# Graph attention layer and filtered message layer with scattered node updates

A Trainium2 kernel in raw Bass, and a series of changes to it. Each change is traced through the code, then its result is given.

The kernel runs two passes over a graph, with one instruction block per engine and explicit semaphores between them. In the node pass, `G` groups of up to 512 rows pass through four slots: SP loads them, Pool adds the bias, PE transposes and multiplies, ACT and DVE normalise, and SP stores `on`. From group `LEAD` on, the same loops also carry `B` blocks of up to 256 edges for the attention scores, whose softmax follows by chunks. The edge pass then walks the blocks again: DVE scans the weighted values and messages, PE applies `ff`, `mix` and `aggregate`, and Pool scatters the finished rows into `out`. Buffers that live at different times share bytes, because stacks such as `last_pass` are closed before later buffers are allocated.

## The inputs

The reference program's inputs, by name, type and shape:

~~~text
x: float32 [50000, 256]
src: int32 [12500]
dst: int32 [12500]
edge_attr_64: float32 [12500, 64]
edge_weight: float32 [12500]
node_type_100: int32 [50000]
L0_gnn_W_qkv: float32 [768, 256]
L0_gnn_b_qkv: float32 [768]
L0_gnn_W_ff: float32 [256, 256]
L0_gnn_b_ff: float32 [256]
L1_gnn_embed_table: float32 [100, 256]
L1_gnn_W_dist: float32 [64, 256]
L1_gnn_b_dist: float32 [256]
L1_gnn_W_comb: float32 [512, 256]
L1_gnn_b_comb: float32 [256]
~~~

## The kernel

This version passes the check below. Parts that the changes do not touch are left out, as marked.

~~~python
from contextlib import ExitStack
import concourse.bass as bass
from concourse import mybir
import numpy as np
P = 128
ALU = mybir.AluOpType
ACT = mybir.ActivationFunctionType
AX = mybir.AxisListType
F32 = mybir.dt.float32
BF16 = mybir.dt.bfloat16
I32 = mybir.dt.int32
F32R = mybir.dt.float32r
EPS = 1e-5
FAR = 1.0e30
SKIP = float(1 << 20)
CUTOFF = 5.0
def after(eng, sem, count):
    if count > 0:
        eng.wait_ge(sem, count)
def build(nc, x, src, dst, attr, weight, ntype, w_qkv, b_qkv, w_ff, b_ff, table, w_dist, b_dist, w_comb, b_comb, out):
    N, D = x.shape
    E, RBF = attr.shape
    SPECIES = table.shape[0]
    DC = D // P
    HD = 32
    HPC = P // HD
    SCALE = float(1.0 / np.sqrt(HD))
    ROWS = 4
    STEP = P * ROWS
    SLOTS = 4
    G = -(-N // STEP)
    REST = N - (G - 1) * STEP
    REST_J = 3
    REST_P = REST // REST_J
    assert REST_P * REST_J == REST and REST_P % 16 == 0 and REST_P <= P and G % 2 == 0
    EB = 2 * P
    B = -(-E // EB)
    T = 2 * B
    FULL_T, REST_E = divmod(E, P)
    TL = 7
    NCH = T // TL
    CH = TL * P
    H8 = D // HD
    RC = NCH * H8
    assert NCH * TL == T and RC <= P
    CHUNKS = 10
    CHUNK = E // CHUNKS
    assert CHUNK * CHUNKS == E
    assert T == FULL_T + 1 and B % 2 == 1 and T <= P
    LEAD = 9
    AFTER = LEAD + B
    ctx = ExitStack()
    def sb(name, shape, dt=F32):
        return ctx.enter_context(nc.sbuf_tensor(name, shape, dt))
    def sem(name):
        return ctx.enter_context(nc.semaphore(name))
    def sems(name):
        return [sem(f"{name}{i}") for i in range(2)]
    ps = ctx.enter_context(nc.psum_tensor("ps", [P, 8, 512], F32))
    def bank(k):
        return ps[:, k, :].rearrange("p (c n) -> p c n", c=2)
    ident = sb("ident", [P, P])
# ... lines 63 to 75 left out
    bff_col = sb("bff_col", [P, DC])
    bqkv = sb("bqkv", [P, 3 * DC])
    raw = ExitStack()
    w_raw = raw.enter_context(nc.sbuf_tensor("w_raw", [P, 3 * DC + DC, D], F32))
    raw.close()
    z_lo = sb("z_lo", [P, 2, DC, ROWS * P], F32R)
    wff = sb("wff", [P, DC, D])
    wd = sb("wd", [RBF + 1, D])
    tab = sb("tab", [SPECIES, D])
    tab2 = sb("tab2", [SPECIES, 2, D], F32R)
    rows_i = sb("rows_i", [T, 3, P], I32)
    rows_f = sb("rows_f", [T, 4, P])
    cols = sb("cols", [P, 4, T])
# ... lines 89 to 105 left out
    zT = whole.enter_context(nc.sbuf_tensor("zT", [P, 2, DC, ROWS * P], F32))
    whole.close()
    z_hi = sb("z_hi", [P, 2, DC, ROWS * P], F32R)
    mix_hi, mix_lo = (sb(n, [P, DC, D], F32R) for n in ("mix_hi", "mix_lo"))
    stat = sb("stat", [P, SLOTS, ROWS, 6])
    mv = sb("mv", [P, SLOTS, ROWS, 2])
    sd1 = sb("sd1", [P, SLOTS, ROWS])
    r1 = sb("r1", [P, SLOTS, ROWS])
    yn = sb("yn", [P, SLOTS, ROWS * D])
    junk = sb("junk", [P, ROWS, D])
    ss = sb("ss", [P, SLOTS, ROWS])
    sd2 = sb("sd2", [P, SLOTS, ROWS])
    r2 = sb("r2", [P, SLOTS, ROWS])
    on = sb("on", [P, SLOTS, ROWS * D])
    flags = sb("flags", [RC, 3])
    row4 = sb("row4", [1, 3, RC])
# ... lines 122 to 131 left out
    def so(name, shape, dt=F32):
        return sorting.enter_context(nc.sbuf_tensor(name, shape, dt))
# ... lines 134 to 146 left out
    def sx(name, shape, dt=F32):
        return softmax.enter_context(nc.sbuf_tensor(name, shape, dt))
# ... lines 149 to 152 left out
    def lp(name, shape, dt=F32):
        return last_pass.enter_context(nc.sbuf_tensor(name, shape, dt))
# ... lines 155 to 163 left out
    t2 = lp("t2", [P, 2, D])
    ye, oe = (lp(n, [P, 2, 2, D]) for n in ("ye", "oe"))
    ejunk = lp("ejunk", [P, 2, D])
    last_pass.close()
    xs, xd = (sb(n, [P, 2, 2, D]) for n in ("xs", "xd"))
    xs_hi, xs_lo, xd_hi, xd_lo = (sb(n, [P, 2, EB], F32R) for n in ("xs_hi", "xs_lo", "xd_hi", "xd_lo"))
    xdT, vT = (sb(n, [P, 2, 2, EB]) for n in ("xdT", "vT"))
    qr, kr = (sb(n, [P, 2, EB]) for n in ("qr", "kr"))
    prod = sb("prod", [P, 2 * D])
    rest = sb("rest", [P, 13 * D])
    s_w = sem("weights_landed")
    s_rows = sem("edge_rows_landed")
    s_pad = sem("pads_set")
# ... lines 177 to 267 left out
    STEPS = ("flag0", "flag1", "flags", "running_maximum", "chunk_maximum", "flag_rows", "link0", "link1", "link2", "links", "far_links",
# ... lines 269 to 290 left out
    e_wdp = sem("filter_product")
    e_msg = sem("messages_ready")
    e_agg = sem("aggregate_ready")
    e_ffp = sem("ff_product")
    e_z = sem("edge_z_ready")
    e_zp = sem("edge_z_transposed")
    e_st = sem("edge_stats")
    e_mv = sem("edge_moments")
    e_s1 = sem("edge_std1")
    e_r1 = sem("edge_rstd1")
    e_mixp = sem("mix_product")
    e_aggp = sem("aggregate_product")
    e_t2 = sem("aggregate_term_copied")
# ... lines 304 to 308 left out
    src_o = nc.dram_tensor("src_o", [E], I32).ap()
    dst_o = nc.dram_tensor("dst_o", [E], I32).ap()
    weight_o = nc.dram_tensor("weight_o", [E], F32).ap()
    attr_o = nc.dram_tensor("attr_o", [E, RBF], F32).ap()
    type_rows = nc.dram_tensor("type_rows", [T * P], F32).ap()
    xd_o = nc.dram_tensor("xd_o", [B, P, 2 * EB], F32).ap()
    v_o = nc.dram_tensor("v_o", [B, P, 2 * EB], F32).ap()
    a_o = nc.dram_tensor("a_o", [H8, T * P], F32).ap()
    same_o = nc.dram_tensor("same_o", [T * P], F32).ap()
# ... lines 318 to 323 left out
    ntype_rows = ntype.rearrange("(n a) -> n a", a=1)
    def inside(g):
        return 0 <= g < G
    def size(g):
        return (REST_P, REST_J) if g == G - 1 else (P, ROWS)
    def half(g, j):
        return 2 + (2 * g + j // 2) % 3
    def split(g):
        return 2 if g == G - 1 else 3
    def within(b):
        return 0 <= b < B
    def in_parts(g):
        return within(g - LEAD)
    def lows(g):
        return DC * min(max(g - LEAD, 0), B)
    def flat(a):
        return a.rearrange("p c n -> p (c n)")
    def own(eng, passed):
        eng.sem_inc(passed, 1)
    A, AB, C = 5, slice(5, 7), 7
    @block.sync
    def _(sp):
        with nc.allow_non_contiguous_dma(reason="bias columns, once"):
            sp.dma_start(wc[:], w_comb.rearrange("(c p) n -> p c n", p=P)).then_inc(s_w1, 16)
            sp.dma_start(bc[:], b_comb.rearrange("(a n) -> a n", a=1).to_broadcast([P, D])).then_inc(s_w1, 16)
            sp.dma_start(bff_row[:], b_ff.rearrange("(a n) -> a n", a=1).to_broadcast([P, D])).then_inc(s_w1, 16)
            sp.dma_start(bff_col[:], b_ff.rearrange("(c p) -> p c", p=P)).then_inc(s_w1, 16)
            sp.dma_start(xin[:, 0, :], x_steps[0]).then_inc(n_x[0], 16)
# ... lines 352 to 360 left out
            for to, a in ((src_o, src), (dst_o, dst), (weight_o, weight)):
                sp.dma_start(to.rearrange("(a n) -> a n", n=CHUNK // 2), a.rearrange("(a n) -> a n", n=CHUNK // 2)).then_inc(o_copied, 16)
        def load(g):
            q = g % SLOTS
            sp.wait_ge(n_z, g - SLOTS + 1)
            sp.wait_ge(n_tp, 2 * (g - SLOTS + 1))
            if size(g) == (P, ROWS):
                sp.dma_start(xin[:, q, :], x_steps[g]).then_inc(n_x[q], 16)
            else:
                sp.dma_start(xin[0:REST_P, q, 0:REST_J * D], x_rest).then_inc(n_x[q], 16)
        def store(g):
            q = g % SLOTS
            sp.wait_ge(n_od, g + 1)
            sp.wait_ge(n_oa, g + 1)
            if size(g) == (P, ROWS):
                sp.dma_start(o_steps[g], on[:, q, :]).then_inc(n_out[q], 16)
            else:
                sp.dma_start(o_rest, on[0:REST_P, q, 0:REST_J * D]).then_inc(n_out[q], 16)
        def edge_rows(k, a):
            n = a.shape[0]
            full = n // P
            to = rows_f if k == 3 else rows_i
            sp.dma_start(to[0:full, k, :], a[0:full * P].rearrange("(t p) -> t p", p=P)).then_inc(s_rows, 16)
            sp.dma_start(to[full:full + 1, k, 0:n - full * P], a[full * P:n].rearrange("(t p) -> t p", t=1)).then_inc(s_rows, 16)
# ... lines 385 to 393 left out
        def attributes():
            with sp.If(sp.value_load(unsorted[0:1, 0:1], min_val=0, max_val=E) < 2):
                sp.dma_start(attr_o, attr).then_inc(o_attr, 16)
        def row(a, lo, hi):
            return a[lo:hi].rearrange("(a n) -> a n", a=1)
        def chunk_load(t):
            if t == 0:
                sp.wait_ge(c_pad, 2)
                sp.dma_start(dch[0:H8, 1:CH + 2], row(dst_o, 0, CH + 1).to_broadcast([H8, CH + 1])).then_inc(c_dst, 16)
            elif t < NCH - 1:
                sp.dma_start(dch[H8 * t:H8 * (t + 1), :], row(dst_o, CH * t - 1, CH * (t + 1) + 1).to_broadcast([H8, CH + 2])).then_inc(c_dst, 16)
            else:
                n = E - (NCH - 1) * CH + 1
                sp.dma_start(dch[RC - H8:RC, 0:n], row(dst_o, E - n, E).to_broadcast([H8, n])).then_inc(c_dst, 16)
        def keep_values(b):
            par = b % 2
            sp.wait_ge(e_v, 2 * (b + 1))
            sp.dma_start(v_o[b], flat(vT[:, par])).then_inc(e_vo[par], 16)
        def keep_receivers(b):
            par = b % 2
            sp.wait_ge(e_xdc, b + 1)
            sp.dma_start(xd_o[b], flat(xdT[:, par])).then_inc(e_xdo[par], 16)
        def same_store(t):
            sp.wait_ge(c_mask, 1)
            sp.dma_start(row(same_o, CH * t, CH * (t + 1)), same_c[H8 * t:H8 * t + 1, :]).then_inc(c_same, 16)
        type_blocks = type_rows.rearrange("(b n) -> b n", n=EB)
        def type_load(n):
            par = n % 2
            after(sp, e_hot, n - 1)
            sp.dma_start(tybc[:, par, :], type_blocks[n:n + 1, :].to_broadcast([P, EB])).then_inc(e_tb[par], 16)
        def attribute_load(n):
            par = n % 2
            after(sp, e_atc, 3 * (n - 1))
            if n == B - 1:
                sp.dma_start(at[:, par, 0, :], attr_o[EB * n:EB * n + P, :]).then_inc(e_at[par], 16)
                sp.dma_start(at[0:REST_E, par, 1, :], attr_o[EB * n + P:E, :]).then_inc(e_at[par], 16)
            else:
                sp.dma_start(at[:, par, :, :], attr_blocks[n]).then_inc(e_at[par], 16)
        def value_load(n):
            par = n % 2
            after(sp, e_ev, n - 1)
            sp.dma_start(flat(v2[:, par]), v_o[n]).then_inc(l_ev[par], 16)
        def attention_load(n):
            par = n % 2
            after(sp, e_ev, n - 1)
            for q in range(HPC):
                sp.dma_start(abc[q * HD:(q + 1) * HD, par],
                             a_o[q:H8:HPC, EB * n:EB * (n + 1)].rearrange("(a c) n -> a c n", a=1).to_broadcast([HD, DC, EB])).then_inc(l_ev[par], 16)
        def same_load(n):
            par = n % 2
            after(sp, e_agg, 2 * (n - 1))
            sp.dma_start(sbc[:, par, :], row(same_o, EB * n, EB * (n + 1)).to_broadcast([P, EB])).then_inc(l_s[par], 16)
        def receiver_load(n):
            par = n % 2
            after(sp, e_z, 2 * (n - 1))
            sp.dma_start(flat(xd2[:, par]), xd_o[n]).then_inc(l_x[par], 16)
# ... lines 450 to 514 left out
    def _(pool):
# ... lines 516 to 528 left out
        def move(t, e0):
            own(pool, s_pool_passed)
            for to, a in ((m_rank, rank_i), (m_src, s_src), (m_dst, s_dst), (m_wgt, s_wgt)):
                pool.tensor_copy(to[:], a[:, t:t + 1] if isinstance(t, int) else a[:, bass.ds(t, 1)]).then_inc(q_col, 1)
            pool.dma_start(m_attr[:], attr[e0:e0 + P, :] if isinstance(t, int) else attr[bass.ds(e0, P), :]).then_inc(q_attr, 16)
            pool.wait_ge(q_col, 4 * (t + 1))
            own(pool, s_pool_passed)
            pool.wait_ge(q_attr, 16 * (t + 1))
            own(pool, s_pool_passed)
            for to, a in ((src_o.rearrange("(n a) -> n a", a=1), m_src), (dst_o.rearrange("(n a) -> n a", a=1), m_dst),
                          (weight_o.rearrange("(n a) -> n a", a=1), m_wgt), (attr_o, m_attr)):
                pool.indirect_dma_start(to, bass.IndirectOffsetOnAxis(m_rank[:], 0), a[:], None,
                                        bounds_check=E - 1, oob_is_err=False).then_inc(q_out, 16)
            pool.wait_ge(q_out, 64 * (t + 1))
        pool.wait_ge(o_flag, 1)
        with pool.If(pool.value_load(unsorted[0:1, 0:1], min_val=0, max_val=E) > 1):
# ... lines 545 to 547 left out
            with nc.allow_non_contiguous_dma(reason="only where the receivers aren't in order"):
                for to, a in ((s_dst, dst), (s_src, src), (s_wgt, weight)):
                    pool.dma_start(to[:, 0:T - 1], a[0:(T - 1) * P].rearrange("(t p) -> p t", p=P)).then_inc(q_cols, 16)
                    pool.dma_start(to[:, T - 1:T], a[E - P:E].rearrange("(p a) -> p a", a=1)).then_inc(q_cols, 16)
            pool.wait_ge(q_base, 4)
            pool.dma_start(dst_chunk[:], dst[0:CHUNK].rearrange("(a n) -> a n", a=1).to_broadcast([P, CHUNK])).then_inc(q_chunk, 16)
            with pool.Fori(1, CHUNKS) as c:
                pool.wait_ge(q_used, c)
                own(pool, s_pool_passed)
                pool.dma_start(dst_chunk[:], dst[bass.ds(c * CHUNK, CHUNK)].rearrange("(a n) -> a n", a=1).to_broadcast([P, CHUNK])).then_inc(q_chunk, 16)
            pool.wait_ge(q_rank, 1)
            pool.wait_ge(o_copied, 16 * 3)
# ... lines 560 to 564 left out
        def z_add(g):
            q = g % SLOTS
            np_, nj = size(g)
            pool.wait_ge(n_x[q], 16 * (g // SLOTS + 1))
            after(pool, n_st, g - 1)
            z = zin[0:np_, g % 2, 0:nj * D].rearrange("p (j d) -> p j d", j=nj)
            xx = xin[0:np_, q, 0:nj * D].rearrange("p (j d) -> p j d", j=nj)
            bb = bff_row[0:np_, :].rearrange("p (a d) -> p a d", a=1).to_broadcast([np_, nj, D])
            pool.tensor_tensor(z, xx, bb, ALU.add).then_inc(n_z, 1)
        def type_gather(t):
            pool.indirect_dma_start(ty[:, t, :], None, ntype_rows, bass.IndirectOffsetOnAxis(src_i[:, t:t + 1], 0)).then_inc(n_ty, 16)
        def gathers(n):
            par = n % 2
            after(pool, e_xdp, n - 1)
            for t in range(2):
                pool.indirect_dma_start(xd[:, par, t, :], None, x, bass.IndirectOffsetOnAxis(idx[:, n, 2 + t:3 + t], 0)).then_inc(e_g[par], 16)
            after(pool, e_xsp, n - 1)
            for t in range(2):
                pool.indirect_dma_start(xs[:, par, t, :], None, x, bass.IndirectOffsetOnAxis(idx[:, n, t:t + 1], 0)).then_inc(e_g[par], 16)
        def weigh(n):
            par = n % 2
            pool.wait_ge(l_ev[par], 80 * (n // 2 + 1))
            after(pool, e_num, 2 * (n - 1))
            after(pool, e_z, 2 * (n - 1))
            pool.tensor_tensor(ev[:, par], abc[:, par], v2[:, par], ALU.mult).then_inc(e_ev, 1)
        def scatter(n):
            par = n % 2
            pool.wait_ge(e_oe, 2 * (n + 1))
            for t in range(2):
                pool.indirect_dma_start(out, bass.IndirectOffsetOnAxis(idx[:, n, 4 + t:5 + t], 0), oe[:, par, t, :], None,
                                        bounds_check=N - 1, oob_is_err=False).then_inc(e_sc[par], 16)
        pool.iota(lane_i[:], [[0, 1]], base=0, channel_multiplier=1).then_inc(s_lane, 1)
        pool.wait_ge(s_w1, 16 * 4)
# ... lines 598 to 636 left out
        for i in range(-1, B + 4):
            if i == 4:
                for q in range(SLOTS):
                    pool.wait_ge(n_out[q], 16 * len(range(q, G, SLOTS)))
            if within(i - 4):
                scatter(i - 4)
            if within(i + 1):
                weigh(i + 1)
        for par in range(2):
            pool.wait_ge(e_sc[par], 32 * len(range(par, B, 2)))
    @block.tensor
    def _(pe):
        mm = pe.matmul
        pe.wait_ge(s_id, 1)
        pe.wait_ge(s_wchain, 7)
# ... lines 652 to 686 left out
        def edge_columns():
            pe.wait_ge(s_ef, 1)
            for k in range(4):
                last = pe.transpose(ps[:, C, k * T:(k + 1) * T], rows_f[:, k, :], ident[0:T, 0:T])
            last.then_inc(s_ep, 1)
        def weight_transposes(k):
            pe.wait_ge(s_w, 16 * 7)
            after(pe, s_wtc, 3 * k)
            after(pe, s_wlo, 2 * k)
            for r in range(4 * DC):
                pe.transpose(ps[:, A + r // 4, (r % 4) * P:(r % 4 + 1) * P], w_raw[:, r, k * P:(k + 1) * P], ident[:]).then_inc(s_wtp, 1)
        def columns(n):
            par = n % 2
            pe.wait_ge(e_g[par], 64 * (n // 2 + 1))
            after(pe, e_prod, n)
            for c in range(DC):
                for t in range(2):
                    last = pe.transpose(bank(A)[:, c, t * P:(t + 1) * P], xd[:, par, t, c * P:(c + 1) * P], ident[:])
            last.then_inc(e_xdp, 1)
            after(pe, e_v, 2 * n)
            for c in range(DC):
                for t in range(2):
                    last = pe.transpose(bank(A + 1)[:, c, t * P:(t + 1) * P], xs[:, par, t, c * P:(c + 1) * P], ident[:])
            last.then_inc(e_xsp, 1)
        def edge_product(to, hi, lo, o):
            for t in range(2):
                e = t * P
# ... lines 714 to 719 left out
        def q_product(b):
            pe.wait_ge(e_xdh, b + 1)
            pe.wait_ge(e_xdl, b + 1)
            after(pe, e_q, b)
            edge_product(bank(C), xd_hi, xd_lo, 0).then_inc(e_qp, 1)
        def k_product(b):
            pe.wait_ge(e_xsh, b + 1)
            pe.wait_ge(e_xsl, b + 1)
            pe.wait_ge(e_xdc, b + 1)
            edge_product(bank(A), xs_hi, xs_lo, D).then_inc(e_kp, 1)
        def v_product(b):
            to = bank(A + 1)
# ... lines 732 to 738 left out
        def score_chunks():
            pe.wait_ge(e_att, B)
            pe.wait_ge(e_prod, B)
            pe.wait_ge(e_v, 2 * B)
            for g in range(TL):
                last = pe.transpose(ps[0:RC, A + g // 4, (g % 4) * P:(g % 4 + 1) * P], att[:, g * RC:(g + 1) * RC], ident[:])
            last.then_inc(c_att, 1)
# ... lines 746 to 755 left out
        def carry_columns(n):
            pe.wait_ge(c_step, step["sum_carries" if n else "maximum_carries"])
            for k in range(2):
                last = mm(ps[0:RC, C, 3 * P + k:3 * P + k + 1], cr[0:1, k, :], one_col[0:1, :], start=True, stop=True)
            last.then_inc(c_colp, 1)
        def type_transposes():
            pe.wait_ge(n_tf, 1)
            pe.wait_ge(c_step, step["difference"])
            pe.transpose(ps[0:T, A, 0:P], tyf[:], ident[:]).then_inc(s_tyt, 1)
        FF, ZP, MIX, AGG, AT, EMB, WD = (0, 1), 2, 3, 4, 5, 6, 7
        def ff(n):
            par = n % 2
            pe.wait_ge(e_num, 2 * (n + 1))
            after(pe, e_z, 2 * (n - 1))
            for c in range(2):
                for k in range(DC):
                    last = mm(bank(FF[par])[:, c, :], wff[:, k, c * P:(c + 1) * P], num[:, par, k, :], start=k == 0, stop=k == DC - 1)
            last.then_inc(e_ffp, 1)
        def z_rows(n):
            par = n % 2
            pe.wait_ge(e_z, 2 * (n + 1))
            after(pe, e_st, n)
            for t in range(2):
                for c in range(DC):
                    last = pe.transpose(bank(ZP)[:, t, c * P:(c + 1) * P], zeT[:, par, c, t * P:(t + 1) * P], ident[:])
            last.then_inc(e_zp, 1)
        def rows_product(to, cols_of, weights, bias):
            for t in range(2):
                if bias:
                    mm(to[:, t, :], ones_r[:], b_rows[:, 2, :], start=True, stop=False)
                for k in range(DC):
                    last = mm(to[:, t, :], cols_of[:, k, t * P:(t + 1) * P], weights[:, k, :], start=k == 0 and not bias, stop=k == DC - 1)
            return last
        def mix(n):
            after(pe, e_y, 2 * n)
            rows_product(bank(MIX), zeT[:, n % 2], w_mix, False).then_inc(e_mixp, 1)
        def aggregate(n):
            pe.wait_ge(e_agg, 2 * (n + 1))
            after(pe, e_t2, n)
            rows_product(bank(AGG), agg[:, n % 3], wc[:, DC:2 * DC, :], True).then_inc(e_aggp, 1)
        def attribute_columns(n):
            pe.wait_ge(e_atc, 3 * (n + 1))
            after(pe, e_atT, n)
            for t in range(2):
                last = pe.transpose(ps[0:RBF + 1, AT, t * P:(t + 1) * P], atc[:, t, :], ident[:])
            last.then_inc(e_atp, 1)
        def embedding(n):
            pe.wait_ge(e_hot, n + 1)
            after(pe, e_emb, n)
            for c in range(2):
                for k in range(2):
                    last = mm(bank(EMB)[:, c, :], tab2[:, k, c * P:(c + 1) * P], hot[0:SPECIES, :], start=k == 0, stop=k == 1)
            last.then_inc(e_embp, 1)
        def filters(n):
            pe.wait_ge(e_atT, n + 1)
            after(pe, e_msg, n)
            for c in range(2):
                last = mm(bank(WD)[:, c, :], wd[:, c * P:(c + 1) * P], atT[:], start=True, stop=True)
            last.then_inc(e_wdp, 1)
# ... lines 815 to 817 left out
        pe.wait_ge(s_hs, 5)
        mm(ps[0:1, 4, 0:1], descents[:], one_col[0:T, :], start=True, stop=True).then_inc(o_sum, 1)
        pe.wait_ge(s_wready, 2)
        pe.wait_ge(o_flag, 1)
        for g in range(G):
# ... lines 823 to 833 left out
            if g == AFTER + 18:
                carry_columns(1)
            if g == AFTER + 33:
                type_transposes()
            if b == 0:
                pe.wait_ge(s_wtc, 6)
                pe.wait_ge(s_wlo, 4)
                pe.wait_ge(s_brow, 2)
            if within(b):
                columns(b)
            z_product(g, 0)
            if inside(g + 1):
                x_transposes(g + 1)
# ... lines 847 to 860 left out
        for i in range(-1, B + 2):
            if within(i + 1):
                attribute_columns(i + 1)
            if i == 1:
                pe.wait_ge(n_tc, 2 * G)
                pe.wait_ge(n_yy, 2 * G)
            if within(i - 1):
                ff(i - 1)
# ... lines 869 to 878 left out
    def _(act):
        def zT_copy(g):
            for c in range(DC):
                act.wait_ge(n_tp, 2 * g + c + 1)
                after(act, n_y, 2 * (g - 1))
                to = z_hi if in_parts(g) else zT
                act.activation(to[:, g % 2, c, :], ps[:, c, :], ACT.Identity, bias=bff_col[:, c:c + 1]).then_inc(n_tc, 1)
        def std1(g):
            q = g % SLOTS
            np_, nj = size(g)
            act.wait_ge(n_mv, g + 1)
            after(act, n_r1, g - SLOTS + 1)
            act.activation(sd1[0:np_, q, 0:nj], mv[0:np_, q, 0:nj, 1], ACT.Sqrt, bias=eps_col[0:np_, :]).then_inc(n_s1, 1)
        def squares(g):
            q = g % SLOTS
            np_, nj = size(g)
            after(act, n_s2, g)
            for j in range(nj):
                if j % 2 == 0:
                    act.wait_ge(n_yy, 2 * g + j // 2 + 1)
                last = act.activation(junk[0:np_, j, :], yn[0:np_, q, j * D:(j + 1) * D], ACT.Square,
                                      scale=float(D ** -0.5), accum_out=ss[0:np_, q, j:j + 1])
            last.then_inc(n_ss, 1)
            act.wait_ge(n_ss, g + 1)
            after(act, n_r2, g - SLOTS + 1)
            act.activation(sd2[0:np_, q, 0:nj], ss[0:np_, q, 0:nj], ACT.Sqrt, bias=eps_col[0:np_, :]).then_inc(n_s2, 1)
        def final(g):
            q = g % SLOTS
            np_, nj = size(g)
            act.wait_ge(n_r2, g + 1)
            after(act, n_out[q], 16 * (g // SLOTS))
            for j in range(split(g)):
                last = act.activation(on[0:np_, q, j * D:(j + 1) * D], yn[0:np_, q, j * D:(j + 1) * D], ACT.Copy,
                                      scale=r2[0:np_, q, j:j + 1])
            last.then_inc(n_oa, 1)
        def weight_copies(k):
            act.wait_ge(s_wtp, 8 * k + 4)
            act.activation(w_hi[:, k, 0:2 * D], ps[:, A, :], ACT.Copy).then_inc(s_wtc, 1)
            act.wait_ge(s_wtp, 8 * k + 8)
            act.activation(w_hi[:, k, 2 * D:3 * D], ps[:, A + 1, 0:D], ACT.Copy).then_inc(s_wtc, 1)
            act.activation(wff[:, k, :], ps[:, A + 1, D:2 * D], ACT.Copy).then_inc(s_wtc, 1)
        def parts(n):
            par = n % 2
            act.wait_ge(e_xdp, n + 1)
            after(act, e_qp, n)
            act.activation(flat(xd_hi), ps[:, A, :], ACT.Copy).then_inc(e_xdh, 1)
            after(act, e_xdo[par], 16 * (n // 2))
            act.activation(flat(xdT[:, par]), ps[:, A, :], ACT.Copy).then_inc(e_xdc, 1)
            act.wait_ge(e_xsp, n + 1)
            after(act, e_vp, n)
            act.activation(flat(xs_hi), ps[:, A + 1, :], ACT.Copy).then_inc(e_xsh, 1)
        def q_copy(b):
            act.wait_ge(e_qp, b + 1)
            after(act, e_prod, b)
            act.activation(flat(qr), ps[:, C, :], ACT.Copy).then_inc(e_q, 1)
        def v_copy(b):
            par = b % 2
            act.wait_ge(e_vp, b + 1)
            after(act, e_vo[par], 16 * (b // 2))
            for c in range(2):
                act.activation(vT[:, par, c, :], bank(A + 1)[:, c, :], ACT.Identity, bias=bqkv[:, 4 + c:5 + c]).then_inc(e_v, 1)
        def scaled(n):
            par = n % 2
            act.wait_ge(e_at[par], 16 * (n // 2 + (2 if n == B - 1 else 1)))
            after(act, e_atp, n)
            for t in range(2):
                act.activation(atc[:, t, 0:RBF], at[:, par, t, :], ACT.Copy, scale=cut[:, n, t:t + 1]).then_inc(e_atc, 1)
            act.activation(atc[:, :, RBF], cut[:, n, 0:2], ACT.Copy).then_inc(e_atc, 1)
        def attribute_copy(n):
            act.wait_ge(e_atp, n + 1)
            after(act, e_wdp, n)
            act.activation(atT[:], ps[0:RBF + 1, 5, 0:EB], ACT.Copy).then_inc(e_atT, 1)
        def embedding_copy(n):
            act.wait_ge(e_embp, n + 1)
            after(act, e_msg, n)
            act.activation(flat(emb), ps[:, 6, :], ACT.Copy).then_inc(e_emb, 1)
        def edge_std1(n):
            act.wait_ge(e_mv, 2 * (n + 1))
            after(act, e_r1, n)
            act.activation(esd1[:], emv[:, :, 1], ACT.Sqrt, bias=eps_col[:]).then_inc(e_s1, 1)
        def agg_term(n):
            act.wait_ge(e_aggp, n + 1)
            after(act, e_y, 2 * n)
            act.activation(flat(t2), ps[:, 4, :], ACT.Copy).then_inc(e_t2, 1)
        def edge_squares(n):
            par = n % 2
            act.wait_ge(e_y, 2 * (n + 1))
# ... lines 966 to 972 left out
        def edge_final(n):
            par = n % 2
            act.wait_ge(e_r2, n + 1)
            after(act, e_sc[par], 32 * (n // 2))
            for t in range(2):
                act.activation(oe[:, par, t, :], ye[:, par, t, :], ACT.Copy, scale=er2[:, t:t + 1]).then_inc(e_oe, 1)
        act.wait_ge(s_w1, 16 * 4)
        zT_copy(0)
        std1(0)
        for g in range(G):
            b = g - LEAD
            if inside(g + 1):
                std1(g + 1)
            if within(b):
                parts(b)
            if inside(g - 1):
                squares(g - 1)
            if inside(g + 1):
                zT_copy(g + 1)
            if inside(g - 2):
                final(g - 2)
            if g == 5:
                act.wait_ge(s_echain, 7)
                act.activation(ct[:, 3, :], ct[:, 2, :], ACT.Sin, bias=half_pi[:], scale=-float(np.pi) / CUTOFF).then_inc(s_sin, 1)
            if g == 6 or g == 7:
                weight_copies(g - 6)
            if g == 3:
                act.wait_ge(s_wready, 2)
                for k in range(DC):
                    act.activation(mix_hi[:, k, :], w_mix[:, k, :], ACT.Copy).then_inc(s_mix, 1)
            if within(b):
                q_copy(b)
                v_copy(b)
            if g == AFTER + 13:
                act.wait_ge(c_step, step["difference"])
                act.activation(ex_c[:], run_c[:], ACT.Exp, scale=SCALE).then_inc(c_ex, 1)
            if g == AFTER + 33:
                act.wait_ge(s_tyt, 1)
                act.activation(ty_rows[:], ps[0:T, A, 0:P], ACT.Copy).then_inc(s_tyc, 1)
        squares(G - 1)
        final(G - 2)
        final(G - 1)
        act.wait_ge(c_out, 16)
        act.wait_ge(c_same, 16 * NCH)
        scaled(0)
        for i in range(-1, B + 3):
            if within(i + 1):
                attribute_copy(i + 1)
            if within(i + 2):
                scaled(i + 2)
            if within(i - 3):
                edge_final(i - 3)
            if within(i - 2):
                edge_std1(i - 2)
                agg_term(i - 2)
            if within(i + 1):
                embedding_copy(i + 1)
            if within(i - 2):
                edge_squares(i - 2)
    @block.vector
    def _(dve):
# ... lines 1034 to 1050 left out
        for c in range(2 * DC):
            dve.tensor_scalar(wc[:, c, :], wc[:, c, :], wc_mean[:, c:c + 1], None, ALU.subtract).then_inc(s_wchain, 1)
        dve.tensor_scalar(bc[:], bc[:], bc_mean[:], None, ALU.subtract).then_inc(s_wchain, 1)
        dve.wait_ge(s_wchain, 7)
        dve.wait_ge(o_rows, 16 * 4)
# ... lines 1056 to 1059 left out
        for c in range(DC):
            dve.tensor_tensor(w_mix[:, c, :], wc[:, c, :], ps[:, 3, 0:D], ALU.subtract).then_inc(s_wready, 1)
        dve.wait_ge(o_sum, 1)
        dve.tensor_copy(unsorted[:], ps[0:1, 4, 0:1]).then_inc(o_flag, 1)
# ... lines 1064 to 1101 left out
        def pairs(a):
            return a.rearrange("p (b t) -> p b t", t=2)
        def edge_floats():
            dve.wait_ge(s_rows, 16 * 8)
            dve.tensor_copy(rows_f[:, 0:3, :], rows_i[:]).then_inc(s_ef, 1)
# ... lines 1107 to 1136 left out
        def stats(g):
            np_, nj = size(g)
            dve.wait_ge(n_z, g + 1)
            after(dve, n_mv, g - SLOTS + 1)
            for j in range(nj):
                last = dve.bn_stats(stat[0:np_, g % SLOTS, j, :], zin[0:np_, g % 2, j * D:(j + 1) * D])
            last.then_inc(n_st, 1)
        def moments(g):
            q = g % SLOTS
            np_, nj = size(g)
            dve.wait_ge(n_st, g + 1)
            after(dve, n_s1, g - SLOTS + 1)
            for j in range(nj):
                last = dve.bn_aggr(mv[0:np_, q, j, :], stat[0:np_, q, j, :])
            last.then_inc(n_mv, 1)
        def rstd1(g):
            q = g % SLOTS
            np_, nj = size(g)
            dve.wait_ge(n_s1, g + 1)
            after(dve, n_yy, 2 * (g - SLOTS + 1))
            dve.reciprocal(r1[0:np_, q, 0:nj], sd1[0:np_, q, 0:nj]).then_inc(n_r1, 1)
# ... lines 1158 to 1169 left out
        def rstd2(g):
            q = g % SLOTS
            np_, nj = size(g)
            dve.wait_ge(n_s2, g + 1)
            after(dve, n_od, g - SLOTS + 1)
            after(dve, n_oa, g - SLOTS + 1)
            dve.reciprocal(r2[0:np_, q, 0:nj], sd2[0:np_, q, 0:nj]).then_inc(n_r2, 1)
        def final(g):
            q = g % SLOTS
            np_, nj = size(g)
            dve.wait_ge(n_r2, g + 1)
            after(dve, n_out[q], 16 * (g // SLOTS))
            for j in range(split(g), nj):
                last = dve.tensor_scalar(on[0:np_, q, j * D:(j + 1) * D], yn[0:np_, q, j * D:(j + 1) * D],
                                         r2[0:np_, q, j:j + 1], None, ALU.mult)
            last.then_inc(n_od, 1)
        def receiver_low(n):
            dve.wait_ge(e_xdc, n + 1)
            dve.wait_ge(e_xdh, n + 1)
            after(dve, e_qp, n)
            dve.tensor_tensor(xd_lo[:], xdT[:, n % 2], xd_hi[:], ALU.subtract).then_inc(e_xdl, 1)
        def source_low(n):
            dve.wait_ge(e_xsh, n + 1)
            after(dve, e_vp, n)
            dve.tensor_tensor(xs_lo[:], bank(A + 1), xs_hi[:], ALU.subtract).then_inc(e_xsl, 1)
        def z_low(g):
            for c in range(DC):
                dve.wait_ge(n_tc, 2 * g + c + 1)
                after(dve, n_y, 2 * (g - 1))
                dve.scalar_tensor_tensor(out=z_lo[:, g % 2, c, :], in0=ps[:, c, :], scalar=bff_col[:, c:c + 1], in1=z_hi[:, g % 2, c, :],
                                         op0=ALU.add, op1=ALU.subtract).then_inc(n_zl, 1)
        by_chunk = att[:].rearrange("p (g r h) -> p r g h", g=TL, h=H8)
        def scores(b):
            dve.wait_ge(e_kp, b + 1)
            dve.wait_ge(e_q, b + 1)
            dve.tensor_tensor(prod[:], ps[:, A, :], flat(qr), ALU.mult).then_inc(e_prod, 1)
            dve.wait_ge(e_prod, b + 1)
            heads = prod[:].rearrange("p (t h f) -> p t h f", t=2, f=HD)
# ... lines 1208 to 1211 left out
                dve.tensor_reduce(by_chunk[:, r, g, :], heads[:, 0], AX.X, ALU.add)
                dve.tensor_reduce(by_chunk[:, r + 1, 0, :], heads[:, 1], AX.X, ALU.add).then_inc(e_att, 1)
        def weight_low(k):
            dve.wait_ge(s_wtc, 3 * (k + 1))
            dve.tensor_tensor(w_lo[:, k, 0:2 * D], ps[:, A, :], w_hi[:, k, 0:2 * D], ALU.subtract).then_inc(s_wlo, 1)
            dve.tensor_tensor(w_lo[:, k, 2 * D:3 * D], ps[:, A + 1, 0:D], w_hi[:, k, 2 * D:3 * D], ALU.subtract).then_inc(s_wlo, 1)
        def bias_parts():
            dve.wait_ge(s_w, 16 * 7)
            dve.tensor_copy(b_raw[:, 2, :], bc[:]).then_inc(s_blow, 1)
            dve.wait_ge(s_blow, 1)
            dve.tensor_copy(b_rows[0:1], b_raw[0:1]).then_inc(s_brow, 1)
            dve.tensor_copy(b_hi[HD:HD + 1], b_raw[HD:HD + 1]).then_inc(s_blow, 1)
            dve.wait_ge(s_blow, 2)
            dve.tensor_tensor(b_rows[HD:HD + 1], b_raw[HD:HD + 1], b_hi[HD:HD + 1], ALU.subtract).then_inc(s_brow, 1)
        def table_parts():
            dve.wait_ge(s_w, 16 * 7)
            dve.tensor_copy(tab2[:, 0, :], tab[:]).then_inc(s_tab, 1)
            dve.wait_ge(s_tab, 1)
            dve.tensor_tensor(tab2[:, 1, :], tab[:], tab2[:, 0, :], ALU.subtract).then_inc(s_tab, 1)
        scores_c = ps[0:RC, AB, :].rearrange("p a n -> p (a n)")[:, 0:CH]
        def in_rows(n, k):
            dve.wait_ge(c_edge, n + 1)
            src = ps[0:1, C, 0:k * P].rearrange("p (k n) -> p k n", n=P)[:, :, 0:RC].rearrange("p k (t h) -> p k h t", h=H8)
            for j in range(k):
                last = dve.tensor_copy(row4[0:1, j, :].rearrange("p (h t) -> p h t", h=H8), src[:, j])
            last.then_inc(c_step, 1)
            dve.wait_ge(c_step, step[("flag_rows", "maximum_rows", "sum_rows")[n]])
        def carries(n, link, first, op):
            dve.tensor_tensor_scan(out=lr[0:1, 0, 1:RC + 1], data0=link[0:1, 2, :], data1=row4[0:1, 0, :], initial=first, op0=op[0], op1=op[1]).then_inc(c_step, 1)
            dve.tensor_tensor_scan(out=lr[0:1, 1, 1:RC + 1][:, ::-1], data0=link[0:1, 3, ::-1], data1=row4[0:1, 1, ::-1], initial=first, op0=op[0], op1=op[1]).then_inc(c_step, 1)
            dve.wait_ge(c_step, step["sum_scans" if n else "maximum_scans"])
            for k in range(2):
                dve.tensor_tensor(cr[0:1, k, :].rearrange("p (t h) -> p h t", h=H8), lr[0:1, k, 2 * k:2 * k + RC].rearrange("p (h t) -> p h t", h=H8),
                                  link[0:1, k, :].rearrange("p (h t) -> p h t", h=H8), op[0]).then_inc(c_step, 1)
        def carry_in(n):
            dve.wait_ge(c_colp, n + 1)
            dve.tensor_copy(carry[:, n, :], ps[0:RC, C, 3 * P:3 * P + 2]).then_inc(c_step, 1)
            dve.wait_ge(c_step, step["sum_columns" if n else "maximum_columns"])
        def softmax_step(k):
            if k == -2:
# ... lines 1252 to 1295 left out
            elif k == 12:
                dve.wait_ge(c_step, step["maximum"])
                dve.tensor_tensor(run_c[:], scores_c, a_c[:], ALU.subtract).then_inc(c_step, 1)
            elif k == 14:
                dve.wait_ge(c_ex, 1)
# ... lines 1301 to 1321 left out
                dve.tensor_tensor(a_c[:], ex_c[:], run_c[:], ALU.mult).then_inc(c_step, 1)
        def sums(n):
            par = n % 2
            dve.wait_ge(l_s[par], 16 * (n // 2 + 1))
            dve.wait_ge(e_ev, n + 1)
            after(dve, e_num, 2 * n)
            after(dve, e_ffp, n - 1)
            for c in range(2):
                dve.tensor_tensor_scan(out=num[:, par, c, :], data0=sbc[:, par, :], data1=ev[:, par, c, :],
                                       initial=num[:, 1 - par, c, EB - 1:EB] if n else 0.0, op0=ALU.mult, op1=ALU.add).then_inc(e_num, 1)
        def edge_z(n):
            par = n % 2
            dve.wait_ge(e_ffp, n + 1)
            dve.wait_ge(l_x[par], 16 * (n // 2 + 1))
            after(dve, e_zp, n - 1)
            after(dve, e_mixp, n - 1)
            for c in range(2):
                dve.scalar_tensor_tensor(out=zeT[:, par, c, :], in0=bank(par)[:, c, :], scalar=bff_col[:, c:c + 1], in1=xd2[:, par, c, :],
                                         op0=ALU.add, op1=ALU.add).then_inc(e_z, 1)
        def messages(n):
            par = n % 2
            now, past = n % 3, (n - 1) % 3
            dve.wait_ge(e_wdp, n + 1)
            dve.wait_ge(e_emb, n + 1)
            after(dve, e_agg, 2 * n)
            dve.tensor_tensor(msg[:], bank(7), emb[:], ALU.mult).then_inc(e_msg, 1)
            dve.wait_ge(e_msg, n + 1)
            after(dve, e_aggp, n - 2)
            for c in range(2):
                dve.tensor_tensor_scan(out=agg[:, now, c, :], data0=sbc[:, par, :], data1=msg[:, c, :],
                                       initial=agg[:, past, c, EB - 1:EB] if n else 0.0, op0=ALU.mult, op1=ALU.add).then_inc(e_agg, 1)
        def onehot(n):
            par = n % 2
            dve.wait_ge(e_tb[par], 16 * (n // 2 + 1))
            after(dve, e_embp, n)
            dve.tensor_scalar(hot[0:SPECIES, :], tybc[0:SPECIES, par, :], lane[0:SPECIES, 0:1], None, ALU.is_equal).then_inc(e_hot, 1)
# ... lines 1358 to 1367 left out
        def edge_y(n):
# ... lines 1369 to 1372 left out
            dve.wait_ge(e_r1, n + 1)
            dve.wait_ge(e_mixp, n + 1)
            dve.wait_ge(e_t2, n + 1)
            after(dve, e_oe, 2 * (n - 1))
# ... lines 1377 to 1379 left out
        def edge_rstd2(n):
            dve.wait_ge(e_s2, n + 1)
            after(dve, e_oe, 2 * n)
            dve.reciprocal(er2[:], esd2[:]).then_inc(e_r2, 1)
# ... lines 1384 to 1446 left out
_INS = ["x", "src", "dst", "edge_attr_64", "edge_weight", "node_type_100", "L0_gnn_W_qkv", "L0_gnn_b_qkv", "L0_gnn_W_ff",
        "L0_gnn_b_ff", "L1_gnn_embed_table", "L1_gnn_W_dist", "L1_gnn_b_dist", "L1_gnn_W_comb", "L1_gnn_b_comb"]
def kernel(**inputs):
# ... lines 1450 to 1455 left out
    for name in _INS:
        a = _np.ascontiguousarray(inputs[name])
        arrays[f"in_{name}_dram"] = a
        args.append(nc.dram_tensor(f"in_{name}_dram", a.shape, _mybir.dt.from_np(a.dtype), kind="ExternalInput").ap())
    out = nc.dram_tensor("out_dram", inputs["x"].shape, _mybir.dt.float32, kind="ExternalOutput").ap()
# ... lines 1461 to 1464 left out
~~~

## The check

Each version is built for the chip and then run in the instruction-level simulator with its race detector on. The run must end, and the outputs must be finite and agree with the reference within bounds. A version can fail by a data race (a PSUM bank conflict among them), a semaphore race, a deadlock, NaN or inf, wrong values, a read of memory that it has not written, or a refusal by the build. The simulator fills memory that was never written with NaN and refuses most reads of bytes that still belong to an earlier tile.

## Change 1, to the kernel above

This one passes the check and is taken as given; some later changes start from it.

~~~diff
--- before.py
+++ after.py
@@ -167,6 +167,7 @@
     last_pass.close()
     xs, xd = (sb(n, [P, 2, 2, D]) for n in ("xs", "xd"))
     xs_hi, xs_lo, xd_hi, xd_lo = (sb(n, [P, 2, EB], F32R) for n in ("xs_hi", "xs_lo", "xd_hi", "xd_lo"))
+    ze_hi, ze_lo = (z_lo[:, 0, c, :].rearrange("p (c n) -> p c n", c=2) for c in range(DC))
     xdT, vT = (sb(n, [P, 2, 2, EB]) for n in ("xdT", "vT"))
     qr, kr = (sb(n, [P, 2, EB]) for n in ("qr", "kr"))
     prod = sb("prod", [P, 2 * D])
@@ -294,6 +295,8 @@
     e_ffp = sem("ff_product")
     e_z = sem("edge_z_ready")
     e_zp = sem("edge_z_transposed")
+    e_zh = sem("edge_z_high_parts")
+    e_zl = sem("edge_z_low_parts")
     e_st = sem("edge_stats")
     e_mv = sem("edge_moments")
     e_s1 = sem("edge_std1")
@@ -587,6 +590,11 @@
             after(pool, e_num, 2 * (n - 1))
             after(pool, e_z, 2 * (n - 1))
             pool.tensor_tensor(ev[:, par], abc[:, par], v2[:, par], ALU.mult).then_inc(e_ev, 1)
+        def edge_z_low(n):
+            pool.wait_ge(e_z, 2 * (n + 1))
+            pool.wait_ge(e_zh, n + 1)
+            after(pool, e_mixp, n)
+            pool.tensor_tensor(flat(ze_lo), flat(zeT[:, n % 2]), flat(ze_hi), ALU.subtract).then_inc(e_zl, 1)
         def scatter(n):
             par = n % 2
             pool.wait_ge(e_oe, 2 * (n + 1))
@@ -642,6 +650,8 @@
                 scatter(i - 4)
             if within(i + 1):
                 weigh(i + 1)
+            if within(i - 1):
+                edge_z_low(i - 1)
         for par in range(2):
             pool.wait_ge(e_sc[par], 32 * len(range(par, B, 2)))
     @block.tensor
@@ -788,7 +798,15 @@
             return last
         def mix(n):
             after(pe, e_y, 2 * n)
-            rows_product(bank(MIX), zeT[:, n % 2], w_mix, False).then_inc(e_mixp, 1)
+            pe.wait_ge(e_zh, n + 1)
+            pe.wait_ge(e_zl, n + 1)
+            for t in range(2):
+                for k in range(DC):
+                    hi, lo = (a[:, k, t * P:(t + 1) * P] for a in (ze_hi, ze_lo))
+                    mm(bank(MIX)[:, t, :], hi, mix_hi[:, k, :], start=k == 0, stop=False)
+                    mm(bank(MIX)[:, t, :], hi, mix_lo[:, k, :], start=False, stop=False)
+                    last = mm(bank(MIX)[:, t, :], lo, mix_hi[:, k, :], start=False, stop=k == DC - 1)
+            last.then_inc(e_mixp, 1)
         def aggregate(n):
             pe.wait_ge(e_agg, 2 * (n + 1))
             after(pe, e_t2, n)
@@ -956,6 +974,10 @@
             act.wait_ge(e_mv, 2 * (n + 1))
             after(act, e_r1, n)
             act.activation(esd1[:], emv[:, :, 1], ACT.Sqrt, bias=eps_col[:]).then_inc(e_s1, 1)
+        def edge_z_high(n):
+            act.wait_ge(e_z, 2 * (n + 1))
+            after(act, e_mixp, n)
+            act.activation(flat(ze_hi), flat(zeT[:, n % 2]), ACT.Copy).then_inc(e_zh, 1)
         def agg_term(n):
             act.wait_ge(e_aggp, n + 1)
             after(act, e_y, 2 * n)
@@ -1022,6 +1044,8 @@
                 scaled(i + 2)
             if within(i - 3):
                 edge_final(i - 3)
+            if within(i - 1):
+                edge_z_high(i - 1)
             if within(i - 2):
                 edge_std1(i - 2)
                 agg_term(i - 2)
~~~

## Change 2, on top of change 1

~~~diff
--- before.py
+++ after.py
@@ -79,7 +79,7 @@
     w_raw = raw.enter_context(nc.sbuf_tensor("w_raw", [P, 3 * DC + DC, D], F32))
     raw.close()
     z_lo = sb("z_lo", [P, 2, DC, ROWS * P], F32R)
-    wff = sb("wff", [P, DC, D])
+    wff_hi, wff_lo = (sb(n, [P, DC, D], F32R) for n in ("wff_hi", "wff_lo"))
     wd = sb("wd", [RBF + 1, D])
     tab = sb("tab", [SPECIES, D])
     tab2 = sb("tab2", [SPECIES, 2, D], F32R)
@@ -168,6 +168,7 @@
     xs, xd = (sb(n, [P, 2, 2, D]) for n in ("xs", "xd"))
     xs_hi, xs_lo, xd_hi, xd_lo = (sb(n, [P, 2, EB], F32R) for n in ("xs_hi", "xs_lo", "xd_hi", "xd_lo"))
     ze_hi, ze_lo = (z_lo[:, 0, c, :].rearrange("p (c n) -> p c n", c=2) for c in range(DC))
+    num_hi, num_lo = (z_lo[:, 1, c, :].rearrange("p (c n) -> p c n", c=2) for c in range(DC))
     xdT, vT = (sb(n, [P, 2, 2, EB]) for n in ("xdT", "vT"))
     qr, kr = (sb(n, [P, 2, EB]) for n in ("qr", "kr"))
     prod = sb("prod", [P, 2 * D])
@@ -295,6 +296,8 @@
     e_ffp = sem("ff_product")
     e_z = sem("edge_z_ready")
     e_zp = sem("edge_z_transposed")
+    e_nh = sem("attention_sum_high_parts")
+    e_nl = sem("attention_sum_low_parts")
     e_zh = sem("edge_z_high_parts")
     e_zl = sem("edge_z_low_parts")
     e_st = sem("edge_stats")
@@ -595,6 +598,11 @@
             pool.wait_ge(e_zh, n + 1)
             after(pool, e_mixp, n)
             pool.tensor_tensor(flat(ze_lo), flat(zeT[:, n % 2]), flat(ze_hi), ALU.subtract).then_inc(e_zl, 1)
+        def sum_low(n):
+            pool.wait_ge(e_num, 2 * (n + 1))
+            pool.wait_ge(e_nh, n + 1)
+            after(pool, e_ffp, n)
+            pool.tensor_tensor(flat(num_lo), flat(num[:, n % 2]), flat(num_hi), ALU.subtract).then_inc(e_nl, 1)
         def scatter(n):
             par = n % 2
             pool.wait_ge(e_oe, 2 * (n + 1))
@@ -650,6 +658,8 @@
                 scatter(i - 4)
             if within(i + 1):
                 weigh(i + 1)
+            if within(i):
+                sum_low(i)
             if within(i - 1):
                 edge_z_low(i - 1)
         for par in range(2):
@@ -702,7 +712,7 @@
         def weight_transposes(k):
             pe.wait_ge(s_w, 16 * 7)
             after(pe, s_wtc, 3 * k)
-            after(pe, s_wlo, 2 * k)
+            after(pe, s_wlo, 3 * k)
             for r in range(4 * DC):
                 pe.transpose(ps[:, A + r // 4, (r % 4) * P:(r % 4 + 1) * P], w_raw[:, r, k * P:(k + 1) * P], ident[:]).then_inc(s_wtp, 1)
         def columns(n):
@@ -775,11 +785,16 @@
         FF, ZP, MIX, AGG, AT, EMB, WD = (0, 1), 2, 3, 4, 5, 6, 7
         def ff(n):
             par = n % 2
-            pe.wait_ge(e_num, 2 * (n + 1))
+            pe.wait_ge(e_nh, n + 1)
+            pe.wait_ge(e_nl, n + 1)
             after(pe, e_z, 2 * (n - 1))
             for c in range(2):
+                to = bank(FF[par])[:, c, :]
                 for k in range(DC):
-                    last = mm(bank(FF[par])[:, c, :], wff[:, k, c * P:(c + 1) * P], num[:, par, k, :], start=k == 0, stop=k == DC - 1)
+                    hi, lo = (w[:, k, c * P:(c + 1) * P] for w in (wff_hi, wff_lo))
+                    mm(to, hi, num_hi[:, k, :], start=k == 0, stop=False)
+                    mm(to, hi, num_lo[:, k, :], start=False, stop=False)
+                    last = mm(to, lo, num_hi[:, k, :], start=False, stop=k == DC - 1)
             last.then_inc(e_ffp, 1)
         def z_rows(n):
             par = n % 2
@@ -855,7 +870,7 @@
                 type_transposes()
             if b == 0:
                 pe.wait_ge(s_wtc, 6)
-                pe.wait_ge(s_wlo, 4)
+                pe.wait_ge(s_wlo, 6)
                 pe.wait_ge(s_brow, 2)
             if within(b):
                 columns(b)
@@ -934,7 +949,7 @@
             act.activation(w_hi[:, k, 0:2 * D], ps[:, A, :], ACT.Copy).then_inc(s_wtc, 1)
             act.wait_ge(s_wtp, 8 * k + 8)
             act.activation(w_hi[:, k, 2 * D:3 * D], ps[:, A + 1, 0:D], ACT.Copy).then_inc(s_wtc, 1)
-            act.activation(wff[:, k, :], ps[:, A + 1, D:2 * D], ACT.Copy).then_inc(s_wtc, 1)
+            act.activation(wff_hi[:, k, :], ps[:, A + 1, D:2 * D], ACT.Copy).then_inc(s_wtc, 1)
         def parts(n):
             par = n % 2
             act.wait_ge(e_xdp, n + 1)
@@ -978,6 +993,10 @@
             act.wait_ge(e_z, 2 * (n + 1))
             after(act, e_mixp, n)
             act.activation(flat(ze_hi), flat(zeT[:, n % 2]), ACT.Copy).then_inc(e_zh, 1)
+        def sum_high(n):
+            act.wait_ge(e_num, 2 * (n + 1))
+            after(act, e_ffp, n)
+            act.activation(flat(num_hi), flat(num[:, n % 2]), ACT.Copy).then_inc(e_nh, 1)
         def agg_term(n):
             act.wait_ge(e_aggp, n + 1)
             after(act, e_y, 2 * n)
@@ -1044,6 +1063,8 @@
                 scaled(i + 2)
             if within(i - 3):
                 edge_final(i - 3)
+            if within(i):
+                sum_high(i)
             if within(i - 1):
                 edge_z_high(i - 1)
             if within(i - 2):
@@ -1239,6 +1260,7 @@
             dve.wait_ge(s_wtc, 3 * (k + 1))
             dve.tensor_tensor(w_lo[:, k, 0:2 * D], ps[:, A, :], w_hi[:, k, 0:2 * D], ALU.subtract).then_inc(s_wlo, 1)
             dve.tensor_tensor(w_lo[:, k, 2 * D:3 * D], ps[:, A + 1, 0:D], w_hi[:, k, 2 * D:3 * D], ALU.subtract).then_inc(s_wlo, 1)
+            dve.tensor_tensor(wff_lo[:, k, :], ps[:, A + 1, D:2 * D], wff_hi[:, k, :], ALU.subtract).then_inc(s_wlo, 1)
         def bias_parts():
             dve.wait_ge(s_w, 16 * 7)
             dve.tensor_copy(b_raw[:, 2, :], bc[:]).then_inc(s_blow, 1)
~~~

The edge pass's `ff` now multiplies F32R parts of `num`, kept in `z_lo[:, 1]`, by `wff_hi` and `wff_lo`, and `weight_low` makes a third increment of `s_wlo`. Two things are to be checked: whether every wait on `s_wlo` matches three increments per `k`, and whether `sum_high` and `sum_low` stand where their waits on `e_num`, `e_nh` and `e_ffp` can always be met.

`weight_low(k)` increments `s_wlo` three times, and its third subtraction reads `ps[:, A + 1, D:2 * D]` after `s_wtc` has reached 3(k + 1), which includes ACT's write of `wff_hi`. PE's `weight_transposes(1)` overwrites both banks only at `s_wlo` 3, after all three reads for k = 0. At `b == 0` PE waits for 6, which is three for each of `DC` = 2, before `columns(0)` writes those banks. The counts match.

`sum_high(n)` stands in ACT's trip n, and `sum_low(n)` in Pool's trip n behind `weigh(n + 1)`. Their `e_num` at 2(n + 1) comes from `sums(n)`, which waits on `weigh(n)` of Pool's trip n - 1 and on `ff(n - 2)`. Their `e_ffp` at n comes from `ff(n - 1)`, whose two parts were issued in trip n - 1. `weigh(n + 1)` asks for `e_num` and `e_z` at 2n, both of block n - 1. Each wait leads to an earlier block or trip, or, as the wait of `sum_low(n)` on `e_nh` does, to an earlier step of the same block.

`sums(n)` may overwrite `num[:, par]` after `ff(n - 2)`, which itself waited for both parts to be taken.

Verdict: it passes the check.

Result: the version passed the check.

## Change 3, on top of change 1

~~~diff
--- before.py
+++ after.py
@@ -1358,7 +1358,8 @@
             dve.wait_ge(e_ffp, n + 1)
             dve.wait_ge(l_x[par], 16 * (n // 2 + 1))
             after(dve, e_zp, n - 1)
-            after(dve, e_mixp, n - 1)
+            after(dve, e_zh, n - 1)
+            after(dve, e_zl, n - 1)
             for c in range(2):
                 dve.scalar_tensor_tensor(out=zeT[:, par, c, :], in0=bank(par)[:, c, :], scalar=bff_col[:, c:c + 1], in1=xd2[:, par, c, :],
                                          op0=ALU.add, op1=ALU.add).then_inc(e_z, 1)
~~~

In `edge_z`, the wait on `e_mixp` before `zeT[:, par]` is rewritten becomes waits on `e_zh` and `e_zl` with the same count. Two things are to be checked: whether `e_zp`, `e_zh` and `e_zl` at `n - 1` cover every reader of the old `zeT[:, par]`, and whether `ze_hi` and `ze_lo` are still held until `mix` has read them.

In the version it starts from, `mix` multiplies `ze_hi` and `ze_lo`; the printed readers of `zeT[:, par]` on other engines are PE's `z_rows`, ACT's `edge_z_high` and Pool's `edge_z_low`. Each signals after its read: `e_zp`, `e_zh`, `e_zl`, once per block. `edge_z(n)` rewrites the half last used by block n - 2, and all three counts at n - 1 mean that block n - 2 has been read. Those readers are covered one by one.

`ze_hi` and `ze_lo` have a single copy, in `z_lo[:, 0]`, which `edge_z` does not write. Their writers keep `after(act, e_mixp, n)` and `after(pool, e_mixp, n)`, so the parts of block n are written only when `mix(n - 1)` has finished reading the earlier ones. This hold does not pass through DVE.

As for progress, the dropped wait on `e_mixp` at n - 1 needed `mix(n - 2)`, and `mix(n - 2)` itself waits for `e_zh` and `e_zl` at n - 1. Whenever the old wait could be met, the two new ones could be met earlier, so no new circle can arise.

Verdict: it passes the check.

Result: the version passed the check.

## Change 4, on top of change 2

~~~diff
--- before.py
+++ after.py
@@ -167,8 +167,8 @@
     last_pass.close()
     xs, xd = (sb(n, [P, 2, 2, D]) for n in ("xs", "xd"))
     xs_hi, xs_lo, xd_hi, xd_lo = (sb(n, [P, 2, EB], F32R) for n in ("xs_hi", "xs_lo", "xd_hi", "xd_lo"))
-    ze_hi, ze_lo = (z_lo[:, 0, c, :].rearrange("p (c n) -> p c n", c=2) for c in range(DC))
-    num_hi, num_lo = (z_lo[:, 1, c, :].rearrange("p (c n) -> p c n", c=2) for c in range(DC))
+    ze_hi, ze_lo = xd_hi, xd_lo
+    num_hi, num_lo = xs_hi, xs_lo
     xdT, vT = (sb(n, [P, 2, 2, EB]) for n in ("xdT", "vT"))
     qr, kr = (sb(n, [P, 2, EB]) for n in ("qr", "kr"))
     prod = sb("prod", [P, 2 * D])
@@ -1371,7 +1371,8 @@
             dve.wait_ge(l_s[par], 16 * (n // 2 + 1))
             dve.wait_ge(e_ev, n + 1)
             after(dve, e_num, 2 * n)
-            after(dve, e_ffp, n - 1)
+            after(dve, e_nh, n - 1)
+            after(dve, e_nl, n - 1)
             for c in range(2):
                 dve.tensor_tensor_scan(out=num[:, par, c, :], data0=sbc[:, par, :], data1=ev[:, par, c, :],
                                        initial=num[:, 1 - par, c, EB - 1:EB] if n else 0.0, op0=ALU.mult, op1=ALU.add).then_inc(e_num, 1)
@@ -1380,7 +1381,8 @@
             dve.wait_ge(e_ffp, n + 1)
             dve.wait_ge(l_x[par], 16 * (n // 2 + 1))
             after(dve, e_zp, n - 1)
-            after(dve, e_mixp, n - 1)
+            after(dve, e_zh, n - 1)
+            after(dve, e_zl, n - 1)
             for c in range(2):
                 dve.scalar_tensor_tensor(out=zeT[:, par, c, :], in0=bank(par)[:, c, :], scalar=bff_col[:, c:c + 1], in1=xd2[:, par, c, :],
                                          op0=ALU.add, op1=ALU.add).then_inc(e_z, 1)
~~~

The parts of `zeT` and `num` move from `z_lo` to `xd_hi`, `xd_lo`, `xs_hi` and `xs_lo`, and `edge_z` and `sums` wait on the parts' semaphores in place of `e_mixp` and `e_ffp`. Two things are to be checked: whether those four buffers share no bytes with `last_pass` buffers live in the edge pass, and whether the new waits cover every reader of `zeT` and `num`.

`xs` and `xd` take 4096 bytes a partition each and are allocated after `last_pass.close()`, so `xs_hi` begins 8192 bytes into the bytes the stack gave back, and the four part buffers run to 16384. `t2`, `ye`, `oe` and `ejunk` alone are 12288 bytes of that stack, entered behind earlier buffers. The four names therefore lie on edge-pass data; `ev` is edge-pass data too, but its allocation is in lines left out.

The parts of `num` come first, in ACT's trip 0. `sum_high(0)` waits for `e_num` at 2 and skips `e_ffp` at count 0. `sums(0)` needs `e_ev` at 1, which proves `weigh(0)` only. Pool issues `weigh(1)` in its trip 0: it waits for `l_ev[1]` at 80, its `e_num` and `e_z` counts are 0, and it writes `ev[:, 1]`. Neither side waits for the other, so ACT's write of `xs_hi` races with Pool's write of `ev` where their bytes meet. The parts of `zeT` in `xd_hi` and `xd_lo` have the same fault, but only from trip 1.

The second place holds: `e_zp`, `e_zh` and `e_zl` cover the printed readers of `zeT`, and `e_nh` and `e_nl` cover ACT's and Pool's reads of `num`.

Verdict: it fails with a data race.

Result: the version failed with a data race.

~~~text
RaceCondition: Single-core race (core 0)
WRITE(xs_hi) without proper synchronization with prior op WRITE(ev) which is Pool instruction #415, but this WRITE is only synchronized with Pool instructions through #414.
Prior Instruction I-3080 :  PL TensorTensor wait:S[values_and_attention_landed1]>=80 out=[dt.float32@ev_set+512:[[1024, 128], [1, 512]]] in=[dt.float32@abc_set+512:[[1024, 128], [1, 512]], dt.float32@v2_set+512:[[1024, 128], [1, 512]]] op=AluOpType.mult  update:S[weighted_values_ready]++1
Current Instruction I-16141 : ACT Activation wait:S[attention_sums_ready]>=2 out=[dt.float32r@xs_hi_set:[[512, 128], [1, 512]]] in=[dt.float32@num_set:[[1024, 128], [1, 512]], 0, 1, 0] func=ActivationFunctionType.Copy  update:S[attention_sum_high_parts]++1
~~~
